# A change to a kernel

A Trainium2 kernel in raw Bass. Each change is traced through the code before it is run; then its result is given, and at the end why.

## The inputs

From the reference program:

~~~python
kernel_name = 'mk_decoder_postln_d1_seqx_r4_4a61b1'
~~~

The reference program's inputs, by name, type and shape:

~~~text
x: float32 [8, 112, 1024]
ctx_4096: float32 [8, 375, 1024]
L0_attn_Wq: float32 [1024, 1024]
L0_attn_Wk: float32 [1024, 1024]
L0_attn_Wv: float32 [1024, 1024]
L0_attn_Wo: float32 [1024, 1024]
L0_ffn_weight: float32 [1024, 1024]
L0_ffn_bias: float32 [1024]
L0_ffn_lora_A: float32 [3, 16, 1024]
L0_ffn_lora_B: float32 [3, 1024, 16]
L0_ffn_lora_start_indices: int32 [4]
~~~

## The kernel

This version passes the check below. Parts that the changes do not touch are left out, as marked.

~~~python
from contextlib import ExitStack
import numpy as np
import concourse.bass as bass
from concourse import mybir
F32 = mybir.dt.float32
F32R = mybir.dt.float32r
I32 = mybir.dt.int32
ALU = mybir.AluOpType
ACT = mybir.ActivationFunctionType
AX = mybir.AxisListType
P = 128
B = 8
S = 112
D = 1024
KT = D // P
HD = 64
PAIRS = D // (2 * HD)
HB = B // 2
HT = HB * S
LK = 375
LKP = LK + 1
CR = 125
CC = LK // CR
R = 16
NA = 3
RA = NA * R
BIAS_ROW = RA
SECOND = 64
EPS = 1e-5
MASKED = -2e9
# ... lines 31 to 36 stand in the diff
NB = 8
A0, X0, W0, S0, F0 = 0, 57344, 114688, 155648, 192000
# ... lines 39 to 43 left out
WO = 2 * TILES
FIRST_HALF = 0
TURNS = ["a0", "a1", "a2", "b0", "b1", "a3", "b2", "a4", "a5", "b3", "a6", "b4", "b5", "b6", "b7"]
AT_TURN = {name: q for q, name in enumerate(TURNS)}
LOW = ["A0", "A1"]
def any_yet(n):
# ... lines 50 to 55 stand in the diff
    return slice(i * P, i * P + P)
def segments(i):
    t, out = i * P, []
    while t < i * P + P:
        b, s = divmod(t, S)
# ... lines 61 to 64 left out
def build(nc, x_feat, x_tok, qkv_w, wo_w, ffn_w, ctx_feat, ctx_tok, starts, rotary, causal,
          identity, route, out):
    st = ExitStack()
    with st:
        def at(name, shape, where, dt=F32):
            return nc.alloc_sbuf_tensor_at(name, shape, dt, offset=BASE + where)
        def sem(name):
            return st.enter_context(nc.semaphore(name))
        x1_rows = nc.dram_tensor("x1_rows", [B * S, D], F32, kind="Internal").ap()
# ... lines 74 to 84 left out
        qk = [[at(f"{n}{i}", [P, B, S], S0 + 7168 * i + 3584 * m)
               for m, n in enumerate(("q_feat", "k_feat"))] for i in range(2)]
        v_feat = at("v_feat", [P, B, S], S0 + 14336)
        v_tok = at("v_tok", [S, B, P], S0 + 17920)
        prob = [at(f"prob{i}", [S, HB, S], S0 + 22016 + 1792 * i) for i in range(4)]
# ... lines 90 to 108 stand in the diff
            size = 4
            for n in shape[1:]:
                size *= n
            spot[0] += -size % 32 + size
            return at(name, shape, spot[0] - (-size % 32 + size), dt)
        cprob_t = small("cprob_t", [CR, CC, S])
        ident = small("ident", [P, P])
# ... lines 116 to 121 left out
        sel = small("sel", [RA, B])
# ... lines 123 to 127 left out
        stats = small("stats", [P, 5, 2, 6])
        norm = [small("norm1", [P, TILES, 6]), small("norm2", [S, B, 6]), small("norm3", [P, TILES, 6])]
        ctop = small("ctop", [S, B, 4])
        assert spot[0] <= 212800, spot
        bank = [st.enter_context(nc.psum_tensor(f"bank{i}", [P, 512], F32)) for i in range(8)]
        PROD = bank[0:2]
        TURN = bank[2:4]
        SCORE = bank[4:6]
        HEADS = bank[6]
        GROUP = [bank[0], bank[7], bank[1]] + [bank[g % 2] for g in range(2 * WO - 3)]
        MIX = [bank[5], bank[7]]
        CSCORE = bank[4]
        CTURN = bank[6]
        const_in, warm_set = sem("const_in"), sem("warm_set")
# ... lines 142 to 154 left out
        heads_done, heads_rounded = sem("heads_done"), sem("heads_rounded")
        heads_rest = sem("heads_rest")
        routed, power_set = sem("routed"), sem("power_set")
        wo_in = [sem(f"wo_in{q}") for q in range(2 * NB)]
        wo_rounded, wo_rest = sem("wo_rounded"), sem("wo_rest")
        x_t_in = [sem(f"x_t_in{i}") for i in range(4)]
        group_done, wo_added, wo_stats = sem("group_done"), sem("wo_added"), sem("wo_stats")
        aggr = [sem(f"aggr{n}") for n in range(3)]
        var_set = [sem(f"var_set{n}") for n in range(3)]
# ... lines 164 to 191 stand in the diff
        @block.sync
        def _(sp):
# ... lines 194 to 204 left out
            for s in range(2, PAIRS):
                for w in range(2):
                    sp.wait_ge(w_mixed, 2 * (s - 2) + w + 1)
                    sp.dma_start(w_raw[w][:, :, :], qkv_w[s, w]).then_inc(w_in[w], 16)
                sp.wait_ge(w_rest, 3 * (s - 2) + 3)
# ... lines 210 to 338 stand in the diff
            i = TILES - 1
            for n in range(2):
                sp.wait_ge(last_ready[1 - n], 1)
                cols = slice(HALF * (1 - n), HALF * (1 - n) + HALF)
                sp.dma_start(out_rows[tile_of(i), cols], y_t[i % 3][:, cols]).then_inc(y_out[i % 3], 16)
# ... lines 344 to 347 left out
        def _(pe):
            def project_part(k, w, h, to):
                for a, b in ((w_hi[w], x_hi), (w_hi[w], x_lo), (w_lo[w], x_hi)):
                    last = pe.matmul(to[:, 0:HT], a[:, k, :], b[:, k, HT * h:HT * h + HT],
# ... lines 352 to 400 left out
            def step(s, u):
# ... lines 402 to 429 left out
                project(2, 1, PROD[1])
                pe.wait_ge(prob_t_kept, 4 * p + 3)
# ... lines 432 to 438 stand in the diff
                    pe.wait_ge(w0_rest[w], 1)
                pe.wait_ge(x_rest, k + 1)
                for h in range(2):
                    last = project_part(k, w, h, (PROD, SCORE)[w][h])
                    if k == KT - 1:
                        last.then_inc(proj_done, 1)
# ... lines 445 to 506 left out
            def wo(i, n):
                g = group_of(i, n, 0)
                wait_bank(g)
                pe.wait_ge(wo_rest, NB * (n + 1))
                for k in range(KT):
                    last = part(0, i, n, k, GROUP[g])
                last.then_inc(group_done, 1)
# ... lines 514 to 527 stand in the diff
                pe.wait_ge(x1_ready, i + 1)
                if q:
                    pe.wait_ge(turn_rest, 2 * q)
                for c in range(2):
                    for k in range(4):
                        f = (4 * c + k) * P
                        last = pe.transpose(TURN[c][:, k * P:k * P + P], x_t[i % 4][:, f:f + P],
                                            ident[:, :])
                    last.then_inc(turned, 1)
            def turn_row(b):
                q = AT_TURN[f"b{b}"]
                pe.wait_ge(x2_ready, b + 1)
                pe.wait_ge(turn_rest, 2 * q)
# ... lines 541 to 547 stand in the diff
                pe.wait_ge(turn_rest, 2 * AT_TURN[f"a{min(b, TILES - 1)}"] + 2)
                if b:
                    pe.wait_ge(cexped, b)
                for j in range(CJ):
                    pe.wait_ge(cf_rest, CJ * b + j + 1)
                    for k in range(CK * j, CK * j + CK):
                        for a, c in ((act_hi, cf_hi), (act_hi, cf_lo), (act_lo, cf_hi)):
                            last = pe.matmul(CSCORE[0:S, 0:LKP], a[:, k, tokens_of(b)], c[:, k, :],
# ... lines 556 to 568 left out
            def cross_mix(b):
# ... lines 570 to 574 left out
                for c in range(CC):
                    pe.wait_ge(ct_in[c], 32 * (b + 1))
                    for n in range(2):
                        last = pe.matmul(MIX[n][0:S, :], cprob_t[:, c, :],
                                         ct[c][:, HALF * n:HALF * n + HALF],
                                         start=(c == 0), stop=(c == CC - 1))
# ... lines 581 to 587 stand in the diff
                    pe.wait_ge(t_added, c)
                to = CTURN
                for k in range(KT):
# ... lines 591 to 595 left out
                    if k > 0:
                        last = pe.matmul(to[:, 0:2 * S], a_both[:, k, :], act_hi[:, k, cols],
# ... lines 598 to 682 left out
        def _(act):
# ... lines 684 to 754 left out
            act.activation(w_hi[2][:, :, :], w_raw[2][:, :, :], ACT.Copy).then_inc(w0_rounded[2], 1)
# ... lines 756 to 760 left out
            for s in range(1, PAIRS - 1):
                step(s)
            def round_wo(q):
                n, at_q = divmod(q, NB)
# ... lines 765 to 772 stand in the diff
            exponentials(p, 0)
# ... lines 774 to 793 left out
            for q in range(NB, NB + 4):
                round_wo(q)
            round_heads(s, 1)
            for q in range(NB + 4, 2 * NB):
# ... lines 798 to 809 stand in the diff
                act.activation(x_t[i % 4][:, :], x_t[i % 4][:, :], ACT.Identity,
# ... lines 811 to 817 stand in the diff
                cols, w = (tile_of(i), P) if name[0] == "a" else (tokens_of(i), S)
                for c in range(2):
                    act.wait_ge(turned, 2 * q + c + 1)
                    act.activation(act_hi[:, 4 * c:4 * c + 4, cols],
                                   TURN[c][:, 0:4 * w].rearrange("p (k s) -> p k s", k=4),
                                   ACT.Copy).then_inc(turn_rounded, 1)
            def cross_exp(b):
                act.wait_ge(cshifted, b + 1)
                if b:
                    act.wait_ge(cturned, b)
                act.activation(cprob[:, 0:LK], CSCORE[0:S, 0:LK], ACT.Exp,
                               bias=ctop[:, b, 1:2], accum_out=ctop[:, b, 2:3]).then_inc(cexped, 1)
            def keep_cprob_t(b):
                act.wait_ge(cturned, b + 1)
                if b:
                    act.wait_ge(ct_used, CC * b)
# ... lines 834 to 856 stand in the diff
                act.wait_ge(group_done, f + 1)
# ... lines 858 to 865 stand in the diff
                act.wait_ge(shift_set[2], i + 1)
                act.activation(y_t[i % 3][:, :], y_t[i % 3][:, :], ACT.Identity,
                               bias=norm[2][:, i, 5:6], scale=norm[2][:, i, 4:5]).then_inc(y_ready, 1)
            for m in range(4):
                round_cf(m)
# ... lines 871 to 969 stand in the diff
            norm_y(0)
            round_turned("b7")
# ... lines 972 to 981 left out
            norm_y(TILES - 2)
            i = TILES - 1
            act.wait_ge(shift_set[2], i + 1)
            act.activation(y_t[i % 3][:, 0:HALF], y_t[i % 3][:, 0:HALF], ACT.Identity,
# ... lines 986 to 992 stand in the diff
            dve.tensor_tensor(mix[:, :, 0, :], raw[:, :, 0, :], raw[:, :, 1, :], ALU.add)
            dve.tensor_tensor(mix[:, :, 1, :], raw[:, :, 0, :], raw[:, :, 1, :],
                              ALU.subtract).then_inc(w0_mixed[0], 1)
            dve.wait_ge(w0_rounded[0], 1)
            dve.tensor_tensor(w_lo[0][:, :, :], w_mix0[:, :, :],
                              w_hi[0][:, :, :].bitcast(F32), ALU.subtract).then_inc(w0_rest[0], 1)
            for k in range(KT):
                dve.wait_ge(x_rounded, k + 1)
                dve.tensor_tensor(x_lo[:, k, :], x_raw[:, k, :], x_hi[:, k, :].bitcast(F32),
                                  ALU.subtract).then_inc(x_rest, 1)
# ... lines 1003 to 1102 left out
            def add_wo(g):
                i, n = GROUPS[g]
                cols, slot = slice(HALF * n, HALF * n + HALF), i % 4
                if n == 0:
                    dve.wait_ge(x_t_in[slot], 32 if i < 4 else 64)
                dve.wait_ge(group_done, g + 1)
                dve.tensor_tensor(x_t[slot][:, cols], GROUP[g][:, :], x_t[slot][:, cols],
                                  ALU.add).then_inc(wo_added, 1)
                dve.wait_ge(wo_added, g + 1)
                dve.bn_stats(stats[:, slot, n, :], x_t[slot][:, cols]).then_inc(wo_stats, 1)
                if n == 1:
                    dve.wait_ge(wo_stats, g + 1)
                    dve.bn_aggr(norm[0][:, i, 0:2], stats[:, slot, :, :]).then_inc(aggr[0], 1)
                    centre(0, i, P)
            def rest_turned(name):
                q, i = AT_TURN[name], int(name[1:])
                cols, w = (tile_of(i), P) if name[0] == "a" else (tokens_of(i), S)
                for c in range(2):
                    ks = slice(4 * c, 4 * c + 4)
                    dve.wait_ge(turn_rounded, 2 * q + c + 1)
                    dve.tensor_tensor(act_lo[:, ks, cols],
                                      TURN[c][:, 0:4 * w].rearrange("p (k s) -> p k s", k=4),
                                      act_hi[:, ks, cols].bitcast(F32),
                                      ALU.subtract).then_inc(turn_rest, 1)
            def cross_top(b):
                dve.wait_ge(cscored, CJ * b + CJ)
# ... lines 1129 to 1131 left out
                dve.tensor_scalar(ctop[:, b, 1:2], ctop[:, b, 0:1], -1.0, None,
                                  ALU.mult).then_inc(cshifted, 1)
# ... lines 1134 to 1164 stand in the diff
                    dve.wait_ge(group_done, f + 1)
                    src = GROUP[f][:, :]
                else:
                    dve.wait_ge(y_kept, f - WO + 1)
                    src = y_t[i % 3][:, HALF * n:HALF * n + HALF]
                dve.bn_stats(stats[:, i % 3, n, :], src).then_inc(y_stats, 1)
                if n == 1:
# ... lines 1172 to 1178 stand in the diff
            rest_turned("a1")
            cross_top(0)
            add_wo(7)
            rest_turned("a2")
# ... lines 1183 to 1192 left out
            rest_turned("a3")
            add_wo(11)
# ... lines 1195 to 1206 stand in the diff
            add_wo(13)
# ... lines 1208 to 1239 left out
        def _(pool):
# ... lines 1241 to 1267 left out
            for s in range(1, PAIRS):
                prepare_w(s)
# ... lines 1270 to 1282 stand in the diff
                v = norm[which][0:width, i, :]
                pool.wait_ge(var_set[which], 2 * i + 2)
                pool.tensor_tensor(v[:, 4:5], v[:, 2:3], minus_half[0:width, :],
                                   ALU.pow).then_inc(rstd_set[which], 1)
                pool.wait_ge(rstd_set[which], i + 1)
# ... lines 1288 to 1371 stand in the diff
def constants():
# ... lines 1373 to 1420 left out
~~~

## The check

Each version is built for the chip and then run in the instruction-level simulator with its race detector on. The run must end, and the outputs must be finite and agree with the reference within bounds. A version can fail by a data race, a semaphore race, a deadlock, NaN or inf, wrong values, a read of memory that it has not written, or a refusal by the build. The simulator fills memory that was never written with NaN and refuses most reads of bytes that still belong to an earlier tile.

## Change 1, to the kernel above

~~~diff
--- before.py
+++ after.py
@@ -31,6 +31,7 @@
 WARM_UP = 6
 SCORE_SCALE = 1.0 / (2.0 * HD ** 0.5)
 TILES = B * S // P
+ROWS = 3
 HALF = D // 2
 CJ = 4
 CK = KT // CJ
@@ -50,6 +51,18 @@
     return n > 0
 def group_of(i, n, ffn):
     return next(g for g in range(WO * ffn, WO * ffn + WO) if GROUPS[g] == (i, n))
+def pieces(b):
+    t, out = b * S, []
+    while t < b * S + S:
+        i, r = divmod(t, P)
+        n = min(P - r, b * S + S - t)
+        out.append((i, r, t - b * S, n))
+        t += n
+    return out
+def piece_in(b, which):
+    return 16 * sum(len(pieces(c)) > which for c in range(b % ROWS, b + 1, ROWS))
+def copies_of(i):
+    return [(b, n) for b in range(B) for n, piece in enumerate(pieces(b)) if piece[0] == i]
 def tokens_of(b):
     return slice(b * S, b * S + S)
 def tile_of(i):
@@ -90,19 +103,23 @@
         prob_t = [at(f"prob_t{i}", [S, HB, S], S0 + 29184 + 1792 * i) for i in range(4)]
         half_w = [[at(f"wo{n}", [P, NB, 2, HALF], where, F32R) for n, where in enumerate((W0, X0))],
                   [at(f"ffn{n}", [P, NB, 2, HALF], where, F32R) for n, where in enumerate((W0, X0))]]
-        wo_raw = ([at(f"wo_raw{q}", [P, 4, P], F0 + 2048 * q) for q in range(NB)]
-                  + [at(f"wo_raw{NB + q}", [P, 4, P], X0 + 32768 + 2048 * q) for q in range(NB)])
+        wo_raw = [at(f"wo_raw{q}", [P, HALF], F0 + 2048 * q) for q in range(NB)]
+        half_raw = [at(f"half_raw{n}", [P, NB, 2, HALF], where) for n, where in enumerate((W0, X0))]
         cf_hi = at("cf_hi", [P, KT, LKP], X0 + 32768, F32R)
         cf_lo = at("cf_lo", [P, KT, LKP], X0 + 32768 + 12032, F32R)
-        cf_raw = [at(f"cf_raw{i}", [P, CK, LKP], W0 + 32768 + 3008 * i) for i in range(2)]
+        cf_raw = at("cf_raw", [P, KT, LKP], X0 + 32768 + 12032)
         ct = [at(f"ctx_tok{c}", [CR, D], S0 + 4096 * c) for c in range(CC)]
-        row = [at(f"row{i}", [S, D], S0 + 12288 + 4096 * i) for i in range(2)]
-        ff_raw = [at(f"ff_raw{i}", [P, 4, P], S0 + 20480 + 2048 * i) for i in range(3)]
-        a_both = at("a_both", [P, KT, P], S0 + 26624, F32R)
-        cprob = at("cprob", [S, LKP], S0 + 30720)
-        b_low = at("b_low", [P, KT, P], S0 + 32224)
+        row = [at(f"row{i}", [S, D], (S0 + 12288, S0 + 16384, S0 + 30720)[i]) for i in range(ROWS)]
+        a_both = at("a_both", [P, KT, P], S0 + 20480, F32R)
+        a_raw = at("a_raw", [P, KT, P], S0 + 20480)
+        cprob = at("cprob", [S, LKP], S0 + 24576)
+        t_sum = at("t_sum", [RA, 2 * S], S0 + 26080)
+        b_hi = at("b_hi", [P, KT, P], W0 + 32768, F32R)
+        b_lo = at("b_lo", [P, KT, P], W0 + 36864, F32R)
+        b_raw = at("b_raw", [P, KT, P], W0 + 36864)
         x_t = [at(f"x_t{i}", [P, D], F0 + 4096 * i) for i in range(4)]
-        t_low = at("t_low", [P, B * S], F0 + 12288)
+        t_both = at("t_both", [P, B * S], S0 + 27008, F32R)
+        warm = at("warm", [P, HT], F0 + 12288)
         y_t = [at(f"y_t{i}", [P, D], F0 + 4096 * i) for i in range(3)]
         spot = [F0 + 16384]
         def small(name, shape, dt=F32):
@@ -164,28 +181,26 @@
         rstd_set = [sem(f"rstd_set{n}") for n in range(3)]
         shift_set = [sem(f"shift_set{n}") for n in range(3)]
         x1_ready = sem("x1_ready")
-        x1_stored = [sem(f"x1_stored{i}") for i in range(4)]
-        row_in = [sem(f"row_in{i}") for i in range(2)]
+        row_in = [[sem(f"row_in{n}_{i}") for i in range(ROWS)] for n in range(2)]
         turned, turn_rounded, turn_rest = sem("turned"), sem("turn_rounded"), sem("turn_rest")
-        cf_in = [sem(f"cf_in{i}") for i in range(2)]
+        cf_in = [sem(f"cf_in{j}") for j in range(CJ)]
         cf_rounded, cf_rest = sem("cf_rounded"), sem("cf_rest")
         ct_in, ct_used = [sem(f"ct_in{c}") for c in range(CC)], sem("ct_used")
         cscored, ctopped, cshifted = sem("cscored"), sem("ctopped"), sem("cshifted")
         cexped, cinverted, cturned = sem("cexped"), sem("cinverted"), sem("cturned")
         cprob_t_kept, cadded, cstats = sem("cprob_t_kept"), sem("cadded"), sem("cstats")
         x2_ready = sem("x2_ready")
-        ff_in = [sem(f"ff_in{i}") for i in range(3)]
+        ff_in = [sem(f"ff_in{u}") for u in range(2 * NB)]
+        a_in, a_rounded, a_rest = sem("a_in"), sem("a_rounded"), sem("a_rest")
         ff_added, ff_rounded, ff_rest = sem("ff_added"), sem("ff_rounded"), sem("ff_rest")
-        b_low_in, low_set = sem("b_low_in"), sem("low_set")
-        t_done, t_part_kept, t_added, t_masked = (sem("t_done"), sem("t_part_kept"),
-                                                  sem("t_added"), sem("t_masked"))
+        b_in, b_rounded, b_rest, low_set = sem("b_in"), sem("b_rounded"), sem("b_rest"), sem("low_set")
+        t_done, t_part_kept, t_added = sem("t_done"), sem("t_part_kept"), sem("t_added")
+        t_rounded, t_rest = sem("t_rounded"), sem("t_rest")
         y_kept, y_stats, y_ready = sem("y_kept"), sem("y_stats"), sem("y_ready")
         last_ready = [sem(f"last_ready{n}") for n in range(2)]
         y_out = [sem(f"y_out{i}") for i in range(3)]
         block = st.enter_context(nc.Block())
         last_s, last_p = PAIRS - 1, PAIRS - 2
-        A_BLOCKS = (8, 9)
-        BLOCKS = [(0, q) for q in range(NB)] + [(2, h) for h in range(2)] + [(1, q) for q in range(NB)]
         def weight(of, n, k, part):
             q, kk = 4 * (k // 4), k % 4
             return half_w[of][n][:, q:q + 4, part, kk * P:kk * P + P]
@@ -210,129 +225,105 @@
                 sp.dma_start(w_raw[2][:, :, :], qkv_w[s, 2]).then_inc(w_in[2], 16)
             def load_wo(n, q):
                 kh, j = divmod(q, 4)
-                sp.dma_start(wo_raw[NB * n + q][:, :, :],
+                to = wo_raw[q][:, :] if n == 0 else half_raw[1][:, q, 1, :]
+                sp.dma_start(to.rearrange("p (k c) -> p k c", k=4),
                              wo_w[4 * n + j, :, 4 * kh:4 * kh + 4, :]).then_inc(wo_in[NB * n + q], 16)
             def load_x(i):
                 if i >= 4:
-                    sp.wait_ge(x1_stored[i - 4], 16)
                     sp.wait_ge(turned, 2 * AT_TURN[f"a{i - 4}"] + 2)
+                    for b, n in copies_of(i - 4):
+                        sp.wait_ge(row_in[n][b % ROWS], piece_in(b, n))
                 for b, s, r, n in segments(i):
                     sp.dma_start(x_t[i % 4][r:r + n, :],
                                  x_tok[s:s + n, b, :, :].rearrange("s k f -> s (k f)")
                                  ).then_inc(x_t_in[i % 4], 16)
             def load_cf(m):
                 b, j = divmod(m, CJ)
-                if m >= 2:
-                    sp.wait_ge(cf_rest, m - 1)
-                sp.dma_start(cf_raw[m % 2][:, :, :],
+                if b:
+                    sp.wait_ge(cscored, CJ * (b - 1) + j + 1)
+                sp.dma_start(cf_raw[:, CK * j:CK * j + CK, :],
                              ctx_feat[b, j // 2, :, CK * (j % 2):CK * (j % 2) + CK, :]
-                             ).then_inc(cf_in[m % 2], 16)
+                             ).then_inc(cf_in[j], 16)
             def load_ct(b):
                 for c in range(CC):
                     if b:
                         sp.wait_ge(ct_used, CC * (b - 1) + c + 1)
                     sp.dma_start(ct[c][0:S, :], ctx_tok[b, 0:S, c, :]).then_inc(ct_in[c], 16)
                     sp.dma_start(ct[c][S:CR, :], ctx_tok[b, S:CR, c, :]).then_inc(ct_in[c], 16)
-            def store_x1(i):
+            def copy_row(b, which):
+                if b >= ROWS:
+                    sp.wait_ge(turned, 2 * AT_TURN[f"b{b - ROWS}"] + 2)
+                i, r, s, n = pieces(b)[which]
                 sp.wait_ge(x1_ready, i + 1)
-                sp.dma_start(x1_rows[tile_of(i), :], x_t[i % 4][:, :]).then_inc(x1_stored[i % 4], 16)
-            def load_row(b):
-                for i in sorted({(b * S) // P, (b * S + S - 1) // P}):
-                    sp.wait_ge(x1_stored[i % 4], 16 * (i // 4 + 1))
-                if b >= 2:
-                    sp.wait_ge(turned, 2 * AT_TURN[f"b{b - 2}"] + 2)
-                sp.dma_start(row[b % 2][:, :], x1_rows[tokens_of(b), :]).then_inc(row_in[b % 2], 16)
+                sp.dma_start(row[b % ROWS][s:s + n, :], x_t[i % 4][r:r + n, :]
+                             ).then_inc(row_in[which][b % ROWS], 16)
             def load_ff(u):
-                if u >= 3:
-                    sp.wait_ge(ff_rest, u - 2)
-                n, q = BLOCKS[u]
-                if n == 2:
-                    src = ffn_w[0, :, 4 * q:4 * q + 4, :]
-                else:
-                    kh, j = divmod(q, 4)
-                    src = ffn_w[1 + 4 * n + j, :, 4 * kh:4 * kh + 4, :]
-                sp.dma_start(ff_raw[u % 3][:, :, :], src).then_inc(ff_in[u % 3], 16)
+                n, q = divmod(u, NB)
+                kh, j = divmod(q, 4)
+                sp.wait_ge(group_done, group_of(TILES - 1, n, 0) + 1)
+                sp.dma_start(half_raw[n][:, q, 1, :].rearrange("p (k c) -> p k c", k=4),
+                             ffn_w[1 + 4 * n + j, :, 4 * kh:4 * kh + 4, :]).then_inc(ff_in[u], 16)
             for q in range(NB):
                 load_wo(0, q)
             sp.wait_ge(proj_done, 6 * PAIRS)
             for q in range(NB):
                 load_wo(1, q)
-            load_cf(0)
-            load_cf(1)
+            for m in range(4):
+                load_cf(m)
             for i in range(4):
                 sp.wait_ge(wo_rest, 2 * i + 2)
                 load_x(i)
             sp.wait_ge(heads_done, 2 * PAIRS)
             load_ct(0)
-            for u in range(3):
-                load_ff(u)
-            sp.dma_start(b_low[0:SECOND, :, :],
-                         ffn_w[1:KT + 1, 0:SECOND, KT, :].rearrange("j p c -> p j c")
-                         ).then_inc(b_low_in, 16)
-            for m in range(2, 6):
+            sp.dma_start(a_raw[:, :, :], ffn_w[0, :, 0:KT, :]).then_inc(a_in, 16)
+            sp.dma_start(b_raw[:, :, :], ffn_w[1:KT + 1, :, KT, :].rearrange("j p c -> p j c")
+                         ).then_inc(b_in, 16)
+            copy_row(0, 0)
+            copy_row(1, 0)
+            for m in range(4, 8):
                 load_cf(m)
-            store_x1(0)
-            load_row(0)
-            store_x1(1)
+            copy_row(1, 1)
             load_x(4)
-            store_x1(2)
-            load_row(1)
+            copy_row(2, 0)
             load_x(5)
-            load_cf(6)
-            load_cf(7)
-            load_x(6)
             for m in range(8, 12):
                 load_cf(m)
+            copy_row(2, 1)
             load_ct(1)
             for m in range(12, 16):
                 load_cf(m)
-            load_row(2)
+            copy_row(3, 0)
+            load_x(6)
             load_ct(2)
-            load_cf(16)
-            load_cf(17)
-            load_ff(3)
-            load_ff(4)
-            load_ff(5)
-            store_x1(3)
-            load_row(3)
+            for u in range(4):
+                load_ff(u)
+            copy_row(3, 1)
+            copy_row(4, 0)
+            for m in range(16, 20):
+                load_cf(m)
             load_ct(3)
-            load_ff(6)
-            load_ff(7)
-            load_ff(8)
-            load_cf(18)
-            load_cf(19)
-            load_cf(20)
-            load_cf(21)
-            store_x1(4)
-            load_row(4)
+            for u in range(4, 8):
+                load_ff(u)
+            copy_row(4, 1)
+            copy_row(5, 0)
+            for m in range(20, 24):
+                load_cf(m)
             load_ct(4)
-            load_ff(9)
-            load_ff(10)
-            store_x1(5)
-            load_cf(22)
-            load_cf(23)
-            load_cf(24)
-            load_cf(25)
-            load_row(5)
+            copy_row(5, 1)
+            copy_row(6, 0)
+            for m in range(24, 28):
+                load_cf(m)
             load_ct(5)
-            store_x1(6)
-            load_ff(11)
-            load_ff(12)
-            load_cf(26)
-            load_cf(27)
-            load_cf(28)
-            load_cf(29)
-            load_row(6)
+            for u in range(8, 12):
+                load_ff(u)
+            copy_row(6, 1)
+            copy_row(7, 0)
+            for m in range(28, 32):
+                load_cf(m)
             load_ct(6)
-            load_ff(13)
-            load_ff(14)
-            load_ff(15)
-            load_cf(30)
-            load_cf(31)
-            load_ff(16)
-            load_row(7)
+            for u in range(12, 16):
+                load_ff(u)
             load_ct(7)
-            load_ff(17)
             for i in range(TILES - 1):
                 sp.wait_ge(y_ready, i + 1)
                 sp.dma_start(out_rows[tile_of(i), :], y_t[i % 3][:, :]).then_inc(y_out[i % 3], 16)
@@ -432,7 +423,7 @@
                 turn_v(s, 0)
             pe.wait_ge(warm_set, 1)
             for _ in range(WARM_UP):
-                pe.matmul(bank[7][:, 0:HT], t_low[:, 0:P], t_low[:, 0:HT], start=True, stop=True)
+                pe.matmul(bank[7][:, 0:HT], warm[:, 0:P], warm[:, :], start=True, stop=True)
             for k, w in ([(k, 0) for k in range(4)] + [(k, 1) for k in range(4)]
                          + [(k, w) for k in range(4, KT) for w in range(2)]):
                 if k == 0:
@@ -514,14 +505,15 @@
             def ffn(i, n):
                 g = group_of(i, n, 1)
                 wait_bank(g)
-                pe.wait_ge(ff_rest, NB + (NB + 2) * n)
+                pe.wait_ge(ff_rest, NB + NB * n)
                 pe.wait_ge(turn_rest, 2 * AT_TURN[f"b{i + 1}"] + 2)
                 for k in range(KT):
                     part(1, i, n, k, GROUP[g], ends=False)
-                pe.wait_ge(b_low_in, 16)
-                pe.wait_ge(low_set, 3)
-                pe.wait_ge(t_masked, (i * P + P - 1) // (2 * S) + 1)
-                pe.matmul(GROUP[g][:, :], t_low[:, tile_of(i)], b_low[:, 4 * n:4 * n + 4, :],
+                pe.wait_ge(b_rest, 1)
+                pe.wait_ge(t_rest, 2 * ((i * P + P - 1) // (2 * S)) + 2)
+                pe.matmul(GROUP[g][:, :], t_both[:, tile_of(i)], b_hi[:, 4 * n:4 * n + 4, :],
+                          start=False, stop=False)
+                pe.matmul(GROUP[g][:, :], t_both[:, tile_of(i)], b_lo[:, 4 * n:4 * n + 4, :],
                           start=False, stop=True).then_inc(group_done, 1)
             def turn_tile(i):
                 q = AT_TURN[f"a{i}"]
@@ -541,7 +533,7 @@
                 for c in range(2):
                     for k in range(4):
                         f = (4 * c + k) * P
-                        last = pe.transpose(TURN[c][:, k * S:k * S + S], row[b % 2][:, f:f + P],
+                        last = pe.transpose(TURN[c][:, k * S:k * S + S], row[b % ROWS][:, f:f + P],
                                             ident[0:S, 0:S])
                     last.then_inc(turned, 1)
             def cross_score(b):
@@ -581,7 +573,7 @@
                     last.then_inc(ct_used, 1)
             def low_rank(c, turns):
                 cols = slice(2 * c * S, 2 * c * S + 2 * S)
-                pe.wait_ge(ff_rest, NB + 2)
+                pe.wait_ge(a_rest, 1)
                 pe.wait_ge(turn_rest, 2 * AT_TURN[f"b{2 * c + 1}"] + 2)
                 pe.wait_ge(cprob_t_kept, turns)
                 if c:
@@ -765,8 +757,8 @@
                 act.wait_ge(wo_in[q], 16)
                 act.wait_ge(proj_done, 6 * PAIRS - 2 + (0, 0, 0, 1, 1, 1, 2, 2)[at_q] if n == 0
                             else 6 * PAIRS)
-                act.activation(half_w[0][n][:, at_q, 0, :], wo_raw[q][:, :, :],
-                               ACT.Copy).then_inc(wo_rounded, 1)
+                src = wo_raw[q][:, :] if n == 0 else half_raw[1][:, at_q, 1, :]
+                act.activation(half_w[0][n][:, at_q, 0, :], src, ACT.Copy).then_inc(wo_rounded, 1)
             s, p = last_s, last_p
             round_w(s, 2)
             keep_v_tok(p, 1)
@@ -798,12 +790,8 @@
                 round_wo(q)
             def round_cf(m):
                 b, j = divmod(m, CJ)
-                act.wait_ge(cf_in[m % 2], 16 * (m // 2) + 16)
-                if b:
-                    act.wait_ge(cscored, CJ * (b - 1) + j + 1)
-                else:
-                    act.wait_ge(wo_rest, 2 * NB)
-                act.activation(cf_hi[:, CK * j:CK * j + CK, :], cf_raw[m % 2][:, :, :],
+                act.wait_ge(cf_in[j], 16 * b + 16)
+                act.activation(cf_hi[:, CK * j:CK * j + CK, :], cf_raw[:, CK * j:CK * j + CK, :],
                                ACT.Copy).then_inc(cf_rounded, 1)
             def norm_x1(i):
                 act.wait_ge(shift_set[0], i + 1)
@@ -811,7 +799,7 @@
                                bias=norm[0][:, i, 5:6], scale=norm[0][:, i, 4:5]).then_inc(x1_ready, 1)
             def norm_x2(b):
                 act.wait_ge(shift_set[1], b + 1)
-                act.activation(row[b % 2][:, :], row[b % 2][:, :], ACT.Identity,
+                act.activation(row[b % ROWS][:, :], row[b % ROWS][:, :], ACT.Identity,
                                bias=norm[1][:, b, 5:6], scale=norm[1][:, b, 4:5]).then_inc(x2_ready, 1)
             def round_turned(name):
                 q, i = AT_TURN[name], int(name[1:])
@@ -834,23 +822,24 @@
                 act.activation(cprob_t[:, :, :], CTURN[0:CR, 0:CC * S],
                                ACT.Copy).then_inc(cprob_t_kept, 1)
             def round_ff(u):
-                n, q = BLOCKS[u]
-                if n == 2:
-                    act.wait_ge(ff_in[u % 3], 16 * (u // 3) + 16)
-                    to = a_both[:, 4 * q:4 * q + 4, :]
+                n, q = divmod(u, NB)
+                if q // 4 == n:
+                    act.wait_ge(ff_added, 4 * n + q % 4 + 1)
                 else:
-                    if q // 4 == n:
-                        act.wait_ge(ff_added, 4 * n + q % 4 + 1)
-                    else:
-                        act.wait_ge(ff_in[u % 3], 16 * (u // 3) + 16)
-                    act.wait_ge(group_done, group_of(TILES - 1, n, 0) + 1)
-                    to = half_w[1][n][:, q, 0, :]
-                act.activation(to, ff_raw[u % 3][:, :, :], ACT.Copy).then_inc(ff_rounded, 1)
+                    act.wait_ge(ff_in[u], 16)
+                act.activation(half_w[1][n][:, q, 0, :], half_raw[n][:, q, 1, :],
+                               ACT.Copy).then_inc(ff_rounded, 1)
+            def round_low():
+                act.wait_ge(a_in, 16)
+                act.activation(a_both[:, :, 0:SECOND], a_raw[:, :, 0:SECOND],
+                               ACT.Copy).then_inc(a_rounded, 1)
+                act.wait_ge(b_in, 16)
+                act.activation(b_hi[:, :, :], b_raw[:, :, :], ACT.Copy).then_inc(b_rounded, 1)
             def keep_t_part(c):
-                cols = slice(2 * c * S, 2 * c * S + 2 * S)
                 act.wait_ge(t_done, c + 1)
-                act.wait_ge(low_set, 3)
-                act.activation(t_low[0:RA, cols], CTURN[SECOND:SECOND + RA, 0:2 * S],
+                if c:
+                    act.wait_ge(t_rest, 2 * c)
+                act.activation(t_sum[:, :], CTURN[SECOND:SECOND + RA, 0:2 * S],
                                ACT.Copy).then_inc(t_part_kept, 1)
             def keep_y(i, n):
                 f = group_of(i, n, 1)
@@ -858,8 +847,9 @@
                 if n == 0 and i >= 3:
                     act.wait_ge(y_out[i % 3], 16 * (i // 3))
                 elif n == 0:
-                    act.wait_ge(x1_stored[i], 32)
                     act.wait_ge(turned, 2 * AT_TURN[f"a{i + 4}"] + 2)
+                    for b, n in copies_of(i + 4):
+                        act.wait_ge(row_in[n][b % ROWS], piece_in(b, n))
                 act.activation(y_t[i % 3][:, HALF * n:HALF * n + HALF], GROUP[f][:, :],
                                ACT.Copy).then_inc(y_kept, 1)
             def norm_y(i):
@@ -871,99 +861,94 @@
             norm_x1(0)
             norm_x1(1)
             round_turned("a0")
+            round_low()
             norm_x1(2)
             round_turned("a1")
+            cross_exp(0)
             round_cf(4)
             round_cf(5)
-            cross_exp(0)
+            keep_cprob_t(0)
+            round_turned("a2")
             round_cf(6)
             round_cf(7)
-            keep_cprob_t(0)
-            round_turned("a2")
+            cross_exp(1)
             round_cf(8)
             round_cf(9)
-            cross_exp(1)
+            keep_cprob_t(1)
+            norm_x2(0)
             round_cf(10)
             round_cf(11)
-            norm_x2(0)
-            keep_cprob_t(1)
+            cross_exp(2)
+            round_turned("b0")
             round_cf(12)
             round_cf(13)
-            cross_exp(2)
-            round_turned("b0")
+            keep_cprob_t(2)
+            norm_x2(1)
             round_cf(14)
             round_cf(15)
-            keep_cprob_t(2)
-            norm_x2(1)
-            round_ff(0)
-            round_ff(1)
-            round_ff(2)
             round_turned("b1")
             norm_x1(3)
             round_turned("a3")
-            round_ff(3)
-            round_ff(4)
-            round_ff(5)
             norm_x2(2)
+            for u in range(4):
+                round_ff(u)
+            cross_exp(3)
+            round_turned("b2")
             round_cf(16)
             round_cf(17)
-            cross_exp(3)
-            round_turned("b2")
             norm_x1(4)
+            keep_cprob_t(3)
+            round_turned("a4")
             round_cf(18)
             round_cf(19)
-            keep_cprob_t(3)
-            round_turned("a4")
-            round_ff(6)
-            round_ff(7)
-            norm_x1(5)
+            cross_exp(4)
+            norm_x2(3)
             round_cf(20)
             round_cf(21)
-            cross_exp(4)
-            norm_x2(3)
-            round_cf(22)
-            round_cf(23)
+            norm_x1(5)
             keep_cprob_t(4)
             round_turned("a5")
             round_turned("b3")
-            round_ff(8)
-            round_ff(9)
+            for u in range(4, 8):
+                round_ff(u)
+            round_cf(22)
+            round_cf(23)
             norm_x1(6)
+            cross_exp(5)
+            norm_x2(4)
             round_cf(24)
             round_cf(25)
-            cross_exp(5)
-            norm_x2(4)
-            round_cf(26)
-            round_cf(27)
             keep_t_part(0)
-            round_ff(10)
-            round_ff(11)
             keep_y(0, 0)
             keep_cprob_t(5)
             round_turned("a6")
             round_turned("b4")
-            round_ff(12)
+            round_cf(26)
+            round_cf(27)
+            round_ff(8)
+            round_ff(9)
+            cross_exp(6)
+            norm_x2(5)
             round_cf(28)
             round_cf(29)
-            cross_exp(6)
-            norm_x2(5)
-            round_cf(30)
-            round_cf(31)
             keep_t_part(1)
-            round_ff(13)
+            round_ff(10)
+            round_ff(11)
             keep_y(1, 0)
             keep_cprob_t(6)
             round_turned("b5")
-            round_ff(14)
-            round_ff(15)
-            round_ff(16)
+            round_cf(30)
+            round_cf(31)
             cross_exp(7)
             norm_x2(6)
             keep_t_part(2)
+            round_ff(12)
+            round_ff(13)
             keep_y(2, 0)
             keep_cprob_t(7)
             round_turned("b6")
-            round_ff(17)
+            round_ff(14)
+            round_ff(15)
             norm_x2(7)
             keep_y(0, 1)
             keep_y(1, 1)
@@ -986,7 +971,7 @@
                            bias=norm[2][:, i, 5:6], scale=norm[2][:, i, 4:5]).then_inc(last_ready[0], 1)
         @block.vector
         def _(dve):
-            dve.memset(t_low[:, 0:HT], 1.0).then_inc(warm_set, 1)
+            dve.memset(warm[:, :], 1.0).then_inc(warm_set, 1)
             dve.wait_ge(w_in[0], 16)
             raw = w_raw[0][:, :, :].rearrange("p k (h t i) -> p (k h) t i", h=2, t=2)
             mix = w_mix0[:, :, :].rearrange("p k (h t i) -> p (k h) t i", h=2, t=2)
@@ -1134,31 +1119,41 @@
             def add_row(b):
                 dve.wait_ge(cexped, b + 1)
                 dve.reciprocal(ctop[:, b, 3:4], ctop[:, b, 2:3]).then_inc(cinverted, 1)
-                dve.wait_ge(row_in[b % 2], 16 * (b // 2) + 16)
+                for n in range(len(pieces(b))):
+                    dve.wait_ge(row_in[n][b % ROWS], piece_in(b, n))
                 dve.wait_ge(ct_used, CC * b + CC)
                 dve.wait_ge(cinverted, b + 1)
                 for n in range(2):
                     cols = slice(HALF * n, HALF * n + HALF)
-                    dve.scalar_tensor_tensor(out=row[b % 2][:, cols], in0=MIX[n][0:S, :],
-                                             scalar=ctop[:, b, 3:4], in1=row[b % 2][:, cols],
+                    dve.scalar_tensor_tensor(out=row[b % ROWS][:, cols], in0=MIX[n][0:S, :],
+                                             scalar=ctop[:, b, 3:4], in1=row[b % ROWS][:, cols],
                                              op0=ALU.mult, op1=ALU.add).then_inc(cadded, 1)
                 for n in range(2):
                     cols = slice(HALF * n, HALF * n + HALF)
                     dve.wait_ge(cadded, 2 * b + n + 1)
-                    dve.bn_stats(stats[0:S, 4, n, :], row[b % 2][:, cols]).then_inc(cstats, 1)
+                    dve.bn_stats(stats[0:S, 4, n, :], row[b % ROWS][:, cols]).then_inc(cstats, 1)
                 dve.wait_ge(cstats, 2 * b + 2)
                 dve.bn_aggr(norm[1][:, b, 0:2], stats[0:S, 4, :, :]).then_inc(aggr[1], 1)
                 centre(1, b, S)
             def mask_t(c):
-                cols = slice(2 * c * S, 2 * c * S + 2 * S)
                 dve.wait_ge(t_part_kept, c + 1)
-                dve.tensor_tensor(t_low[0:RA, cols], CTURN[0:RA, 0:2 * S], t_low[0:RA, cols],
+                dve.tensor_tensor(t_sum[:, :], CTURN[0:RA, 0:2 * S], t_sum[:, :],
                                   ALU.add).then_inc(t_added, 1)
+                dve.wait_ge(low_set, 2)
                 dve.wait_ge(t_added, c + 1)
-                dve.tensor_tensor(t_low[0:RA, cols].rearrange("p (b s) -> p b s", b=2),
-                                  t_low[0:RA, cols].rearrange("p (b s) -> p b s", b=2),
-                                  sel[:, 2 * c:2 * c + 2].unsqueeze(2).broadcast_to([RA, 2, S]),
-                                  ALU.mult).then_inc(t_masked, 1)
+                for h in range(2):
+                    cols = tokens_of(2 * c + h)
+                    dve.tensor_scalar(t_both[0:RA, cols], t_sum[:, h * S:h * S + S],
+                                      sel[:, 2 * c + h:2 * c + h + 1], None,
+                                      ALU.mult).then_inc(t_rounded, 1)
+                for h in range(2):
+                    cols = tokens_of(2 * c + h)
+                    dve.wait_ge(t_rounded, 2 * c + h + 1)
+                    dve.scalar_tensor_tensor(out=t_both[SECOND:SECOND + RA, cols],
+                                             in0=t_sum[:, h * S:h * S + S],
+                                             scalar=sel[:, 2 * c + h:2 * c + h + 1],
+                                             in1=t_both[0:RA, cols].bitcast(F32),
+                                             op0=ALU.mult, op1=ALU.subtract).then_inc(t_rest, 1)
             def measure_y(i, n):
                 f = group_of(i, n, 1)
                 if i == TILES - 1 and n == 1:
@@ -1172,7 +1167,12 @@
                     dve.wait_ge(y_stats, f - WO + 1)
                     dve.bn_aggr(norm[2][:, i, 0:2], stats[:, i % 3, :, :]).then_inc(aggr[2], 1)
                     centre(2, i, P)
-            for g in range(6):
+            for g in range(3):
+                add_wo(g)
+            dve.wait_ge(heads_done, 2 * PAIRS)
+            dve.memset(t_both[32:SECOND, :].bitcast(F32), 1.0).then_inc(low_set, 1)
+            dve.memset(t_both[SECOND:P, :].bitcast(F32), 0.0).then_inc(low_set, 1)
+            for g in range(3, 6):
                 add_wo(g)
             rest_turned("a0")
             add_wo(6)
@@ -1195,12 +1195,6 @@
             cross_top(3)
             rest_turned("b2")
             add_wo(12)
-            dve.wait_ge(x1_stored[3], 16)
-            dve.wait_ge(turned, 2 * AT_TURN["a3"] + 2)
-            dve.memset(t_low[32:SECOND, :], 1.0).then_inc(low_set, 1)
-            dve.memset(t_low[SECOND:P, :], 0.0).then_inc(low_set, 1)
-            dve.wait_ge(heads_done, 2 * PAIRS)
-            dve.memset(b_low[SECOND:P, :, :], 0.0).then_inc(low_set, 1)
             rest_turned("a4")
             add_row(3)
             cross_top(4)
@@ -1270,13 +1264,14 @@
             def rest_wo(q):
                 n, at_q = divmod(q, NB)
                 pool.wait_ge(wo_rounded, q + 1)
-                pool.tensor_tensor(half_w[0][n][:, at_q, 1, :], wo_raw[q][:, :, :],
+                src = wo_raw[q][:, :] if n == 0 else half_raw[1][:, at_q, 1, :]
+                pool.tensor_tensor(half_w[0][n][:, at_q, 1, :], src,
                                    half_w[0][n][:, at_q, 0, :].bitcast(F32),
                                    ALU.subtract).then_inc(wo_rest, 1)
             def rest_cf(m):
                 j = m % CJ
                 pool.wait_ge(cf_rounded, m + 1)
-                pool.tensor_tensor(cf_lo[:, CK * j:CK * j + CK, :], cf_raw[m % 2][:, :, :],
+                pool.tensor_tensor(cf_lo[:, CK * j:CK * j + CK, :], cf_raw[:, CK * j:CK * j + CK, :],
                                    cf_hi[:, CK * j:CK * j + CK, :].bitcast(F32),
                                    ALU.subtract).then_inc(cf_rest, 1)
             def power(which, i, width):
@@ -1288,84 +1283,82 @@
                 pool.tensor_tensor(v[:, 5:6], v[:, 3:4], v[:, 4:5],
                                    ALU.mult).then_inc(shift_set[which], 1)
             def add_one(u):
-                n, q = BLOCKS[u]
-                pool.wait_ge(ff_in[u % 3], 16 * (u // 3) + 16)
-                pool.tensor_tensor(ff_raw[u % 3][:, q % 4, :], ff_raw[u % 3][:, q % 4, :], ident[:, :],
-                                   ALU.add).then_inc(ff_added, 1)
+                n, q = divmod(u, NB)
+                block = half_raw[n][:, q, 1, P * (q % 4):P * (q % 4) + P]
+                pool.wait_ge(ff_in[u], 16)
+                pool.tensor_tensor(block, block, ident[:, :], ALU.add).then_inc(ff_added, 1)
             def rest_ff(u):
-                n, q = BLOCKS[u]
+                n, q = divmod(u, NB)
                 pool.wait_ge(ff_rounded, u + 1)
-                if n == 2:
-                    ks = slice(4 * q, 4 * q + 4)
-                    pool.tensor_tensor(a_both[:, ks, SECOND:P], ff_raw[u % 3][:, :, SECOND:P],
-                                       a_both[:, ks, SECOND:P].bitcast(F32),
-                                       ALU.subtract).then_inc(ff_rest, 1)
-                else:
-                    pool.tensor_tensor(half_w[1][n][:, q, 1, :], ff_raw[u % 3][:, :, :],
-                                       half_w[1][n][:, q, 0, :].bitcast(F32),
-                                       ALU.subtract).then_inc(ff_rest, 1)
+                pool.tensor_tensor(half_w[1][n][:, q, 1, :], half_raw[n][:, q, 1, :],
+                                   half_w[1][n][:, q, 0, :].bitcast(F32),
+                                   ALU.subtract).then_inc(ff_rest, 1)
+            def rest_low():
+                pool.wait_ge(a_rounded, 1)
+                pool.tensor_tensor(a_both[:, :, SECOND:P], a_raw[:, :, SECOND:P],
+                                   a_both[:, :, 0:SECOND].bitcast(F32),
+                                   ALU.subtract).then_inc(a_rest, 1)
+                pool.wait_ge(b_rounded, 1)
+                pool.tensor_tensor(b_lo[:, :, :], b_raw[:, :, :], b_hi[:, :, :].bitcast(F32),
+                                   ALU.subtract).then_inc(b_rest, 1)
             pool.wait_ge(power_set, 1)
             for q in range(2 * NB):
                 rest_wo(q)
-            for m in range(4):
+            rest_cf(0)
+            rest_cf(1)
+            power(0, 0, P)
+            rest_cf(2)
+            rest_cf(3)
+            power(0, 1, P)
+            rest_low()
+            power(0, 2, P)
+            for m in range(4, 8):
                 rest_cf(m)
-            for i in range(3):
-                power(0, i, P)
-            add_one(0)
-            add_one(1)
-            add_one(2)
-            for m in range(4, 12):
-                rest_cf(m)
+            rest_cf(8)
+            rest_cf(9)
             power(1, 0, S)
-            for m in range(12, 16):
+            for m in range(10, 14):
                 rest_cf(m)
             power(1, 1, S)
-            rest_ff(0)
-            rest_ff(1)
-            rest_ff(2)
+            rest_cf(14)
+            rest_cf(15)
             power(0, 3, P)
-            add_one(3)
-            rest_ff(3)
-            rest_ff(4)
-            rest_ff(5)
             power(1, 2, S)
+            for u in range(4):
+                add_one(u)
+            for u in range(4):
+                rest_ff(u)
             rest_cf(16)
+            rest_cf(17)
             power(0, 4, P)
-            for m in range(17, 20):
-                rest_cf(m)
-            rest_ff(6)
-            rest_ff(7)
+            rest_cf(18)
+            rest_cf(19)
+            power(1, 3, S)
+            rest_cf(20)
+            rest_cf(21)
             power(0, 5, P)
-            rest_cf(20)
-            power(1, 3, S)
-            for m in range(21, 24):
+            for u in range(4, 8):
+                rest_ff(u)
+            rest_cf(22)
+            rest_cf(23)
+            power(0, 6, P)
+            power(1, 4, S)
+            for m in range(24, 28):
                 rest_cf(m)
             rest_ff(8)
             rest_ff(9)
-            power(0, 6, P)
-            rest_cf(24)
-            rest_cf(25)
-            power(1, 4, S)
-            rest_cf(26)
-            rest_cf(27)
+            power(1, 5, S)
+            rest_cf(28)
+            rest_cf(29)
             rest_ff(10)
             rest_ff(11)
-            rest_ff(12)
-            rest_cf(28)
-            rest_cf(29)
-            power(1, 5, S)
             rest_cf(30)
             rest_cf(31)
-            rest_ff(13)
-            add_one(14)
-            rest_ff(14)
-            add_one(15)
-            rest_ff(15)
-            add_one(16)
-            rest_ff(16)
             power(1, 6, S)
-            add_one(17)
-            rest_ff(17)
+            for u in range(12, 16):
+                add_one(u)
+            for u in range(12, 16):
+                rest_ff(u)
             power(1, 7, S)
             for i in range(TILES):
                 power(2, i, P)
~~~

### Trace

1. The hunks in order.
   - ROWS, pieces, piece_in and copies_of are added.
   - Allocations: half_raw over W0/X0, cf_raw over cf_lo, a_raw over a_both, b_raw over b_lo, three rows, t_sum, t_both, warm.
   - Semaphores: x1_stored and t_masked go. row_in is 2x3, cf_in 4 and ff_in 16; a_*, b_*, t_rounded and t_rest are new.
   - sync: the DRAM round trip becomes copy_row, and the loads are reordered.
   - PE: warm, ffn with two low-rank matmuls, row slots, the a_rest wait.
   - ACT: round_wo, round_cf, round_ff, round_low, keep_t_part, keep_y and a new order.
   - DVE: memsets of t_both, mask_t, add_row.
   - Pool: in-place residuals, rest_low and a new order.

2. Space, relative to S0. ct ends at 12288, row0 and row1 at 20480, a_both at 24576, cprob at 26080 (1504 bytes). t_sum takes 896 bytes to 26976, t_both 27008 to 30592, row2 30720 to 34816; F0 starts at 36352. In W0, the half ends at 32768, b_hi at 36864 and b_lo at 40960, exactly S0. In X0, cf_lo ends at 56832, under 57344. No live pair overlaps beyond the intended aliases.

3. Are the old tenants gone? Sync waits `proj_done, 6 * PAIRS` before load_wo(1,q) and load_cf, which write X0, and `heads_done, 2 * PAIRS` before the a_raw, b_raw and row writes in S0 and W0. The DVE memsets of t_both wait heads_done too. warm sits where t_low did. load_x(i) waits wo_rest 2i+2, covering wo_raw[2i] and wo_raw[2i+1]. Closed.

4. Pieces: b0 (0,0,0,112); b1 (0,112,0,16), (1,0,16,96); b3 (2,80,0,48), (3,0,48,64); b6 (5,32,0,96), (6,0,96,16); b7 (6,16,0,112). piece_in(6,0)=48, piece_in(6,1)=32, piece_in(7,0)=48. add_row waits only existing pieces. copy_row(b) for b >= 3 waits turned of b-3, which follows the DVE wait on that slot, so no increment of a later copy can meet an earlier wait. The Trainium skill's DMA page says only the full 16 means landed, and that in-flight DMAs should not share a semaphore; the two pieces of a row use separate ones.

5. Reuse of x_t. load_x(4) waits copies (0,0), (1,0); load_x(5) waits (1,1), (2,0); load_x(6) waits (2,1), (3,0). Each is issued earlier on sync, so none waits for itself. keep_y(0,0) waits (4,1), (5,0); keep_y(2,0) waits (6,1), (7,0). In keep_y, `for b, n in copies_of(i + 4)` overwrites the parameter n, which then picks the y_t columns. Does it end at another half? copies_of(4)=[(4,1),(5,0)], copies_of(5)=[(5,1),(6,0)], copies_of(6)=[(6,1),(7,0)]: n ends at 0 each time, the value it entered with, and f was computed before. Harmless.

6. cf in place. load_cf(m) for b >= 1 waits `cscored, CJ * (b - 1) + j + 1`, so PE has finished that slice of hi and lo. round_cf waits cf_in[j] >= 16b+16, which carries that order onward; rest_cf waits cf_rounded. The dropped wo_rest wait guarded wo_raw[8..15], which no longer exist. Closed.

7. ffn weights. load_ff(u) waits the last wo group of half n, so no wo matmul still reads it. add_one touches u=0..3 and 12..15; round_ff waits ff_added 1..4 and 5..8 for exactly those, and block q%4 is the diagonal one. The residual is in place after ff_rounded. PE waits ff_rest 8 or 16. Closed.

8. Low rank A. ACT rounds columns 0:64, then Pool writes 64:128 as raw minus rounded 0:64. This needs A duplicated in the input. The old code took the residual of columns 64:128 and summed both CTURN halves, so its correctness needed the same duplication. Closed.

9. t_both. The memsets set 32:64 to 1 and 64:128 to 0. mask_t waits low_set 2, then writes rows 0:48 and 64:112. Both tensor inputs start at partition 0, so the DVE quadrant hazard does not arise. keep_t_part(c) waits t_rest 2c before rewriting t_sum. PE waits 2 for i=0 and 8 for i=6. Row 48 keeps the ones. The low part in rows 64:112 needs B duplicated in `ffn_w[1:KT+1, :, KT, :]`; the packing is left out. Without the duplicate only the residual of t would be lost. Whether the builder accepts float32r operands partly filled through `.bitcast(F32)` is not shown; the Trainium skill does not say, and 0 and 1 are exact.

10. Deadlock by reordering. ACT now puts round_cf(26) and round_cf(27) after keep_y(0,0). Could PE need them first? cross_score(6) waits turn_rest of a6, and round_turned("a6") followed keep_y(0,0) and keep_cprob_t(5) in the passing code, so PE issues ffn(0,0) and the turn before cross_score(6). For round_cf(6), (7), (30), (31) the same pattern is likely, but the PE order is left out. No printed line contradicts it.

11. load_x(6) now follows load_cf(12..15), load_ct(1) and copy_row(3,0), so it needs cross_score(2), cross_mix(0) and turned b0. None of these by itself reads tile 6. The DVE lines around add_wo(8) to add_wo(10) are left out; no cycle is visible. load_ff(0) waits a group that the old round_ff(0) also awaited before norm_x1(3), so that wait can be met. load_ff(8) needs the last wo group, whose tile 6 is already loaded.

12. Pool against ACT. Pool does rest_cf(8), (9), then power(1,0), while ACT does norm_x2(0) before round_cf(10). It does power(1,1) after rest_cf(13), and ACT does norm_x2(1) after round_cf(13). Pool's rest_cf(18), (19), power(1,3), rest_cf(20) match ACT's norm_x2(3) before round_cf(20). At the end rest_cf(31), power(1,6), add_one(12) match too. No crossed pair. Sixteen ff_in and the rest add about 21 semaphores; the total cannot be formed.

13. Weighing: no fault is certain. The riskiest new access is the y_t write over x_t tiles that copy_row still reads, closed by the row_in waits in keep_y. What remains is the hidden PE and DVE order for a deadlock, and the float32r memset for the build. The forecast is a pass.

Verdict before the run: it passes the check (chance of passing: 70 in 100).

### Result

The version passed the check.

## Why change 1 passed

A near version deadlocked:

~~~text
DeadlockException: Deadlock detected!
simulate(): machine quiescent with 54 timeline(s) still parked — deadlock:
  core 0 I-254: parked on SemWait { wait: SyncWait { sync_type: semaphore, id: 185, ant_name: Some("turned"), wait_mode: sem_ge_imm, wait_value: Some(8), wait_reg: None }, receive_overhead_ns: 0 }
  core 0 I-2665: parked on SemWait { wait: SyncWait { sync_type: semaphore, id: 193, ant_name: Some("cf_rest"), wait_mode: sem_ge_imm, wait_value: Some(9), wait_reg: None }, receive_overhead_ns: 29 }
~~~

From that version to this one (the hunks that bear on the fault; 10 others are left out):

~~~diff
--- before.py
+++ after.py
@@ -32,4 +32,5 @@
 SCORE_SCALE = 1.0 / (2.0 * HD ** 0.5)
 TILES = B * S // P
+ROWS = 3
 HALF = D // 2
 CJ = 4
@@ -107,5 +110,5 @@
         cf_raw = at("cf_raw", [P, KT, LKP], X0 + 32768 + 12032)
         ct = [at(f"ctx_tok{c}", [CR, D], S0 + 4096 * c) for c in range(CC)]
-        row = [at(f"row{i}", [S, D], S0 + 12288 + 4096 * i) for i in range(2)]
+        row = [at(f"row{i}", [S, D], (S0 + 12288, S0 + 16384, S0 + 30720)[i]) for i in range(ROWS)]
         a_both = at("a_both", [P, KT, P], S0 + 20480, F32R)
         a_raw = at("a_raw", [P, KT, P], S0 + 20480)
@@ -248,11 +251,11 @@
                     sp.dma_start(ct[c][0:S, :], ctx_tok[b, 0:S, c, :]).then_inc(ct_in[c], 16)
                     sp.dma_start(ct[c][S:CR, :], ctx_tok[b, S:CR, c, :]).then_inc(ct_in[c], 16)
-            def copy_row(b):
-                if b >= 2:
-                    sp.wait_ge(turned, 2 * AT_TURN[f"b{b - 2}"] + 2)
-                for i, r, s, n in pieces(b):
-                    sp.wait_ge(x1_ready, i + 1)
-                    sp.dma_start(row[b % 2][s:s + n, :], x_t[i % 4][r:r + n, :]
-                                 ).then_inc(row_in[b % 2], 16)
+            def copy_row(b, which):
+                if b >= ROWS:
+                    sp.wait_ge(turned, 2 * AT_TURN[f"b{b - ROWS}"] + 2)
+                i, r, s, n = pieces(b)[which]
+                sp.wait_ge(x1_ready, i + 1)
+                sp.dma_start(row[b % ROWS][s:s + n, :], x_t[i % 4][r:r + n, :]
+                             ).then_inc(row_in[which][b % ROWS], 16)
             def load_ff(u):
                 n, q = divmod(u, NB)
@@ -276,21 +279,25 @@
             sp.dma_start(b_raw[:, :, :], ffn_w[1:KT + 1, :, KT, :].rearrange("j p c -> p j c")
                          ).then_inc(b_in, 16)
-            copy_row(0)
-            copy_row(1)
+            copy_row(0, 0)
+            copy_row(1, 0)
             for m in range(4, 8):
                 load_cf(m)
+            copy_row(1, 1)
             load_x(4)
-            copy_row(2)
+            copy_row(2, 0)
+            load_x(5)
             for m in range(8, 12):
                 load_cf(m)
+            copy_row(2, 1)
             load_ct(1)
-            load_x(5)
             for m in range(12, 16):
                 load_cf(m)
+            copy_row(3, 0)
+            load_x(6)
             load_ct(2)
-            load_x(6)
-            copy_row(3)
             for u in range(4):
                 load_ff(u)
+            copy_row(3, 1)
+            copy_row(4, 0)
             for m in range(16, 20):
                 load_cf(m)
~~~

The place most exposed to a stall is the in-order sync queue. The new `copy_row` can stop it on a PE turn while `load_cf` calls that PE needs stand behind it.

The near version did so. With two row slots, `copy_row(2)` waited for `turned` of b0: `AT_TURN` is 3, so 2 * 3 + 2 = 8, the value in the message. `load_cf(8)` to `load_cf(11)` followed it. `cf_rest` 9 is `CJ * b + j + 1` for b = 2, j = 0, so PE was in `cross_score(2)` and, by the message, had not yet turned row 0. The two parked instructions are likely sync's and PE's.

Here `ROWS = 3` and `if b >= ROWS` leave `copy_row(2, 0)` and `copy_row(2, 1)` without that wait. The first copy waiting for 8 is `copy_row(3, 0)`, issued after `load_cf(8)` to `load_cf(15)`, so scores 2 and 3 have their loads queued ahead of it. The third slot, at `S0 + 30720` up to S0 + 34816, overlaps nothing live. The rule comes from the code and the message: one queue issues in order, so a wait must not stand before a load that its own fulfilment needs.

The trace in hindsight. The forecast was right, but the deciding point was only brushed. Step 4 notes that `copy_row(b)` waits from b = 3. Step 11 lists what `load_x(6)` needs, and neither asks whether a copy's `turned` wait precedes the loads of an earlier score. Step 10 rests on the left-out PE order ("the same pattern is likely"), step 11 on left-out DVE lines, and step 9's remark on an unduplicated B is a guess about unseen packing. The pass settles the doubts on deadlock, on the build taking the float32r memsets through `.bitcast(F32)` and on the semaphore total, all for the simulator check. It shows that the packing of A and B gives values within the bounds. It does not prove that B is duplicated, since by step 9 a missing duplicate might cost only the residual of t. No chip run is shown.

To carry over. When DRAM-staged rows become on-chip copies with slot reuse on a shared in-order DMA queue, compute each copy's `turned` value and check that every load PE needs before that turn is issued ahead of the wait.
